# A change to a kernel

A Trainium2 kernel in raw Bass. Each change is traced through the code before it is run; then its result is given, and at the end why.

## The inputs

From the reference program:

~~~python
kernel_name = 'mk_metaformer_d1_conv_nchw256_r4_01f3b1'
~~~

The reference program's inputs, by name, type and shape:

~~~text
x: float32 [8, 64, 32, 32]
L0_conv_Wqkv: float32 [192, 64]
L0_conv_bqkv: float32 [192]
L0_conv_Wout: float32 [64, 64]
L0_conv_bout: float32 [64]
L0_ffn_Wr: float32 [64, 8]
L0_ffn_br: float32 [8]
L0_ffn_W1: float32 [8, 64, 128]
L0_ffn_b1: float32 [8, 128]
L0_ffn_W2: float32 [8, 128, 64]
L0_ffn_b2: float32 [8, 64]
L0_ffn_gamma: float32 [64]
L0_ffn_beta: float32 [64]
~~~

## The kernel

This version passes the check below. Parts that the changes do not touch are left out, as marked.

~~~python
from contextlib import ExitStack
import concourse.bass as bass
from concourse import mybir
from concourse.alu_op_type import AluOpType as ALU
F32 = mybir.dt.float32
F16 = mybir.dt.float16
BF16 = mybir.dt.bfloat16
U32 = mybir.dt.uint32
ACT = mybir.ActivationFunctionType
AX_X = mybir.AxisListType.X
P = 128
B, C, N = 8, 64, 1024
NP = B // 2
CH = N // P
G2 = 2 * CH
HALF = N // 2
HEADS = 8
D = C // HEADS
E, F = 8, 128
TOP = 2
CAPACITY = float(-(-(B * N * 5 // 4) // E))
EPS_C, EPS_T = 1e-6, 1e-5
S_U, S_W = 16.0, 64.0
# ... lines 24 to 36 left out
def build_program(nc, x_tok, x_cha, small, w12, consts, constb, out):
    with ExitStack() as ctx:
        def sb(name, shape, dt=F32):
            return ctx.enter_context(nc.sbuf_tensor(name, shape, dt))
        def sem(name):
            return ctx.enter_context(nc.semaphore(name))
# ... lines 43 to 45 left out
        w12_sb = sb("w12_sb", [P, E * F])
        XT = sb("XT", [P, NP, N])
        X = sb("X", [P, NP, N])
        T = sb("T", [P, NP, N])
# ... lines 50 to 56 stand in the diff
        H = sb("H", [P, 2, 2, N])
        ZS, V, OUT = U, XT, XT
        wTc = sb("wTc", [P, 3 * C + E])
        wvc = sb("wvc", [P, C])
        bqs = sb("bqs", [P, 1])
        w1hl = sb("w1hl", [P, E, 2, F], F16)
        w2c = sb("w2c", [P, E * C])
        b2c = sb("b2c", [P, E])
        bst = sb("bst", [P, 2, 2 * G2, 6])
        cmp1 = sb("cmp1", [P, 2, 4, 2 * G2])
        rt1 = sb("rt1", [P, 2, 2 * G2])
        Gs = sb("Gs", [P, 2, 2 * (P + 2)])
        p1s = sb("p1s", [P, 2, 2, C])
        vbs = sb("vbs", [P, 2, 2, 2, C])
        sm = sb("sm", [P, 2, 2, C])
# ... lines 72 to 74 left out
        A = sb("A", [P, 2, 2, C])
        B1s = sb("B1s", [P, 2, 2, C])
        MTs = sb("MTs", [P, NP, P])
        cbs = sb("cbs", [P, NP])
        RW = sb("RW", [P, 2, HALF])
        cmp2 = sb("cmp2", [P, 2, 4, 2 * G2])
        seed = sb("seed", [P, 2 * G2], U32)
        nwt = sb("nwt", [P, 3, 2 * G2])
        r2 = sb("r2", [P, NP, G2])
        r3 = sb("r3", [P, NP, G2])
        v3 = sb("v3", [P, NP, G2])
        rd = sb("rd", [P, 2, 2, G2])
# ... lines 87 to 93 stand in the diff
        wk = sb("wk", [P, B, TOP])
# ... lines 95 to 99 left out
        def w(name, p0=0, p1=P):
            a, b = OFF_W[name]
            return wsm[p0:p1, a:b]
        def cf(name, p0=0, p1=P):
            a, b = OFF_C[name]
            return cst[p0:p1, a:b]
        def cb(name, p0=0, p1=P):
            a, b = OFF_B[name]
            return cstb[p0:p1, a:b]
# ... lines 109 to 112 left out
        WQ, WK, WR = slice(0, C), slice(C, 2 * C), slice(3 * C, 3 * C + E)
        pA = ctx.enter_context(nc.psum_tensor("pA", [P, N], F32))
        pB = ctx.enter_context(nc.psum_tensor("pB", [P, N], F32))
        pC = ctx.enter_context(nc.psum_tensor("pC", [P, N], F32))
        pS = ctx.enter_context(nc.psum_tensor("pS", [P, HALF], F32))
        pM = ctx.enter_context(nc.psum_tensor("pM", [P, HALF], F32))
# ... lines 119 to 141 stand in the diff
                sp.dma_start(XT[:, p, :], x_tok[:, p, :]).then_inc(s_xt[p], 16)
            for p in range(NP):
                sp.dma_start(X[:, p, :], x_cha[:, p, :]).then_inc(s_x[p], 16)
            sp.dma_start(w12_sb[:, :], w12).then_inc(s_w12, 16)
            for p in range(NP):
                for half, src, done in ((0, HI, s["hi"]), (1, LO, s["lo"])):
                    sp.wait_ge(done, p + 1)
                    for b in range(2):
# ... lines 150 to 159 stand in the diff
            act.dma_start(cst[:, :], consts).then_inc(s_cst, 16)
# ... lines 161 to 167 stand in the diff
            def softmax_exp(g):
                act.wait_ge(s["sms"], g + 1)
                for l in range(2):
                    last = nc.scalar.activation(Ex[:, g, l, :], sm[:, g, l, :], ACT.Exp, bias=nmx[:, g, l:l + 1],
                                                accum_out=ssum[:, g, 0, l:l + 1])
# ... lines 173 to 188 stand in the diff
            def evac_rows(p):
                act.wait_ge(s["row"], p + 1)
                if p >= 2:
                    act.wait_ge(s["mom"], p - 1)
# ... lines 193 to 229 stand in the diff
                act.wait_ge(s["mm1"], 2 * step + b + 1)
                if step >= 2:
                    act.wait_ge(s["mm2"], step - 1)
                nc.scalar.activation(H[:, step % 2, b, :], h_ps[b][:, :], ACT.Gelu,
                                     bias=b1g[:, p % 2, b, k:k + 1],
                                     scale=1.0 / (S_U * S_W)).then_inc(s["gelu"], 1)
            def square_z(p):
# ... lines 237 to 239 left out
                nc.scalar.activation(SQ[:, p % 2, :], ZS[:, p, :], ACT.Square).then_inc(s["sq3"], 1)
            def evac_rows3(p):
                act.wait_ge(s["row3"], p + 1)
                if p >= 2:
                    act.wait_ge(s["mom3"], p - 1)
# ... lines 245 to 261 stand in the diff
        def _(pool):
            count = [0]
            def link(ins):
                count[0] += 1
                ins.then_inc(s["pool"], 1)
# ... lines 267 to 292 stand in the diff
                    pool.wait_ge(s["gelu"], 2 * TOP * (p - 1))
# ... lines 294 to 304 left out
            def gather_w2(p, regs):
                if p >= 2:
                    pool.wait_ge(s["mm2"], TOP * (p - 1))
                    pool.wait_ge(s["c2d"], p - 1)
                for k in range(TOP):
                    for b in range(2):
                        e, wrep = regs[2 * k + b], wk[:, 2 * p + b, k:k + 1]
# ... lines 312 to 317 stand in the diff
            regs = gather_w1(0)
# ... lines 319 to 329 stand in the diff
            def link(ins, between=None):
                count[0] += 1
                ins.then_inc(s["dve"], 1)
                if between:
                    between()
                dve.wait_ge(s["dve"], count[0])
            def rsqrt(v, y, t, q, out, done, between=None):
                link(nc.vector.tensor_scalar(q, v.bitcast(U32), 1, None, ALU.logical_shift_right), between)
                link(nc.vector.tensor_scalar(y.bitcast(U32), q, -1.0, float(0x5F3759DF), ALU.mult, ALU.add), between)
                for n in range(3):
# ... lines 340 to 342 left out
                    to = out if n == 2 else y
                    ins = nc.vector.scalar_tensor_tensor(out=to, in0=t, scalar=1.5, in1=y, op0=ALU.add, op1=ALU.mult)
# ... lines 345 to 348 left out
            def token_stats(i):
                p, g = i // G2, i % G2
# ... lines 351 to 361 stand in the diff
                nc.vector.tensor_tensor(cmp1[:, g, 1, :], ve, vo, ALU.add)
                link(nc.vector.tensor_tensor(cmp1[:, g, 0, :], me, mo, ALU.subtract), between)
                link(nc.vector.tensor_tensor(cmp1[:, g, 2, :], cmp1[:, g, 0, :], cmp1[:, g, 0, :], ALU.mult), between)
                link(nc.vector.scalar_tensor_tensor(out=cmp1[:, g, 1, :], in0=cmp1[:, g, 2, :], scalar=C / 4.0,
                                                    in1=cmp1[:, g, 1, :], op0=ALU.mult, op1=ALU.add), between)
# ... lines 367 to 387 stand in the diff
                                                    scalar=bqs[:, 0:1],
                                                    in1=cf("mask").unsqueeze(1).broadcast_to([P, 2, C]),
# ... lines 390 to 396 stand in the diff
                link(nc.vector.reciprocal(ssum[:, g, 1, :], ssum[:, g, 0, :]))
                nc.vector.tensor_tensor(A[:, g, :, :], Ex[:, g, :, :],
                                        ssum[:, g, 1, :].unsqueeze(2).broadcast_to([P, 2, C]),
# ... lines 400 to 413 stand in the diff
                pm = moments_of(pM)
                nc.vector.tensor_scalar(by_half(cmp2[:, g, 0, cols]), pm[:, 0], 1.0 / S_U, None, ALU.mult)
                nc.vector.tensor_scalar(by_half(cmp2[:, g, 1, cols]), pm[:, 1], 1.0 / S_U ** 2, EPS_T / S_U ** 2,
                                        ALU.mult, ALU.add).then_inc(s["red2"], 1)
            def rstd2(g):
                dve.wait_ge(s["red2"], 2 * (g + 1))
                link(nc.vector.tensor_tensor(cmp2[:, g, 2, :], cmp2[:, g, 0, :], cmp2[:, g, 0, :], ALU.mult))
                link(nc.vector.tensor_tensor(cmp2[:, g, 3, :], cmp2[:, g, 1, :], cmp2[:, g, 2, :], ALU.subtract))
                if g >= 1:
# ... lines 423 to 439 stand in the diff
                last = token_stats(i)
                done_stats[0] += 1
            link(last)
# ... lines 443 to 506 stand in the diff
            dve.wait_ge(s["rexp1"], 1)
# ... lines 508 to 513 left out
            link(nc.vector.tensor_tensor(be(rout[:, 3, :]), be(rout[:, 0, :]),
                                         rsm[:, 5, :].unsqueeze(1).broadcast_to([P, B, E]), ALU.mult))
# ... lines 516 to 535 stand in the diff
            link(nc.vector.reciprocal(wk[:, :, 0], rsm[:, 3, :]))
            nc.vector.tensor_tensor(wk[:, :, 1], wk[:, :, 0], rsm[:, 7, :], ALU.mult).then_inc(s["wkd"], 1)
            def bias2(p):
                dve.wait_ge(s["g2"], 2 * TOP * (p + 1))
                for b in range(2):
                    rows = slice(b * C, (b + 1) * C)
# ... lines 542 to 547 left out
                nc.vector.tensor_scalar(ZS[:, p, :], y_ps[:, :], c2[:, p:p + 1], None, ALU.add).then_inc(s["zs"], 1)
            def rstd3(p):
                dve.wait_ge(s["mom3"], p + 1)
                pm = moments_of(pM)
                nc.vector.tensor_scalar(by_half(v3[:, p, :]), pm[:, 0], EPS_T, None, ALU.add).then_inc(s["red3"], 1)
# ... lines 553 to 555 left out
                else:
                    dve.wait_ge(s["pow3"], p)
                rsqrt(v3[:, p, :], nwt[:, 0, 0:G2], nwt[:, 1, 0:G2], seed[:, 0:G2], r3[:, p, :], s["pow3"])
            def rows3(p):
# ... lines 560 to 605 stand in the diff
                    last = nc.tensor.transpose(ut[:, j * P:(j + 1) * P], UT[:, p, j, 1:P + 1], cf("ident"))
                last.then_inc(s["tb"], 1)
            def att_p1(g):
                pe.wait_ge(s["gs"], g + 1)
# ... lines 610 to 652 stand in the diff
                        last = mm(pM[32 * q:32 * (q + 1), k * 256:(k + 1) * 256], cf("mean2"),
                                  src[:, q * 256:(q + 1) * 256], start=True, stop=True)
                last.then_inc(done, 1)
            def moment_columns(n, rw, done):
                for k in range(n):
# ... lines 658 to 673 stand in the diff
                    last = mm(dst[:, k * P:(k + 1) * P], cb("sel")[0:3 * G2, j * P:(j + 1) * P],
# ... lines 675 to 681 stand in the diff
            def spread3(p, h):
                pe.wait_ge(s["rr3"], p + 1)
                if 2 * p + h >= 1:
                    pe.wait_ge(s["vv"], 2 * p + h)
                spread(rb3, h * CH // 2, CH // 2, p).then_inc(s["rb3"], 1)
# ... lines 687 to 693 left out
            last.then_inc(s["wcp"], 1)
# ... lines 695 to 759 stand in the diff
                    pe.wait_ge(s_st[p], 64)
                for b in range(2):
                    pe.wait_ge(s["g1"], 2 * step + b + 1)
                    if step >= 1:
                        pe.wait_ge(s["gelu"], 2 * (step - 1) + b + 1)
                    for a in range(2):
                        for h in range(2):
                            cols = slice(h * HALF, (h + 1) * HALF)
# ... lines 768 to 770 left out
            def down(step):
# ... lines 772 to 781 left out
                for h in range(2):
                    cols = slice(h * HALF, (h + 1) * HALF)
# ... lines 784 to 786 left out
                last.then_inc(s["mm2"], 1)
# ... lines 788 to 822 stand in the diff
    import numpy as np
# ... lines 824 to 828 left out
    def rows(a):
# ... lines 830 to 873 left out
~~~

## The check

Each version is built for the chip and then run in the instruction-level simulator with its race detector on. The run must end, and the outputs must be finite and agree with the reference within bounds. A version can fail by a data race, a semaphore race, a deadlock, NaN or inf, wrong values, a read of memory that it has not written, or a refusal by the build. The simulator fills memory that was never written with NaN and refuses most reads of bytes that still belong to an earlier tile.

## Change 1, to the kernel above

~~~diff
--- before.py
+++ after.py
@@ -50,7 +50,7 @@
         UT = sb("UT", [P, NP, CH, P + 2])
         U = sb("U", [P, NP, N])
         SQ = sb("SQ", [P, 2, N])
-        UF = sb("UF", [P, 2, N])
+        UF = sb("UF", [P, NP, N])
         HI = sb("HI", [P, NP, N], F16)
         LO = sb("LO", [P, NP, N], F16)
         ST = sb("ST", [P, B, N], F16)
@@ -87,7 +87,11 @@
         R3 = sb("R3", [P, 2, 3, G2], BF16)
         RR = sb("RR", [3 * G2, 2, P], BF16)
         su = sb("su", [P, NP])
-        rout = sb("rout", [P, 6, B * E])
+        wrbd = sb("wrbd", [P, 2 * E])
+        sw = sb("sw", [P, B * E])
+        ones_m = sb("ones_m", [P, P])
+        rout = sb("rout", [P, 4, B * E])
+        rx = sb("rx", [P, 2, (E + 1) * B])
         rsm = sb("rsm", [P, 8, B])
         m8 = sb("m8", [P, B, 8])
         i8 = sb("i8", [P, B, 8], U32)
@@ -119,23 +123,38 @@
         ut, rb, cv = pA, pB, pC
         h_ps, y_ps, rb3 = [pA, pB], pC, pS
         G1 = P + 2
-        ps_g = pS[:, 0:2 * G1]
-        ps_p1 = pS[:, 260:388].rearrange("p (l c) -> p l c", l=2)
-        ps_vb = pS[:, 0:128].rearrange("p (l c) -> p l c", l=2)
-        ps_s = pS[:, 128:256].rearrange("p (l c) -> p l c", l=2)
-        ps_b1, ps_mt, ps_cb = ps_p1, ps_vb, pS[:, 388:390]
-        ps_rt = pM[0:3 * G2, 0:P // 2].bitcast(BF16)
-        ps_lg = [pS[:, 0:NP * E], pC[:, 0:NP * E]]
+        small_bank = [pS, pB]
+        def pair_view(ap):
+            return ap.rearrange("p (l c) -> p l c", l=2)
+        ps_g = [q[:, 0:2 * G1] for q in small_bank]
+        ps_p1 = [pair_view(q[:, 260:388]) for q in small_bank]
+        ps_vb = [pair_view(q[:, 0:128]) for q in small_bank]
+        ps_s = [pair_view(q[:, 128:256]) for q in small_bank]
+        ps_b1, ps_mt, ps_cb = ps_p1, ps_vb, [q[:, 388:390] for q in small_bank]
+        ps_w2 = pB[:, HALF:N]
+        ps_rt2 = pB[0:3 * G2, 0:P].bitcast(BF16)
+        ps_rt3 = pS[0:3 * G2, 0:P // 2].bitcast(BF16)
+        ps_lg = pS[:, 0:B * E]
         s_cst, s_cstb, s_wsm, s_w12 = sem("s_cst"), sem("s_cstb"), sem("s_wsm"), sem("s_w12")
         s_xt = [sem(f"s_xt{p}") for p in range(NP)]
         s_x = [sem(f"s_x{p}") for p in range(NP)]
+        s_ut = [sem(f"s_ut{p}") for p in range(NP)]
         s_st = [sem(f"s_st{p}") for p in range(NP)]
         s_out = [sem(f"s_out{p}") for p in range(NP)]
-        names = ("ones clear wcp wcv ut gram gs tb u p1 p1s s_ps sms exs a_sb b1 b1s mt mts cbs conv t sq row rw mom "
+        names = ("ones clear onesm wrb sw wcp wcv gram gs tb u p1 p1s s_ps sms exs a_sb b1 b1s mt mts cbs conv t sq row rw mom "
                  "v1 v2 pow1 pow2 red2 r3 rt rr rb uf hi lo w1p w1h w1l w2p w2v lg rexp1 rexp2 rexp3 rx1 rx2 rx3 wkd top "
                  "g1 g2 c2d mm1 gelu mm2 zs sq3 row3 rw3 mom3 red3 pow3 s3 rt3 rr3 rb3 vv fin tbeta dve pool").split()
         s = {n: sem("s_" + n) for n in names}
         block = ctx.enter_context(nc.Block())
+        def scale_tokens(engine, queue, p):
+            g, l = p // 2, p % 2
+            queue.wait_ge(s["pow1"], g + 1)
+            queue.wait_ge(s["ones"], 1)
+            engine.tensor_tensor(
+                UT[:, p, :, 1:P + 1].rearrange("p j (b c) -> p j b c", b=2),
+                XT[:, p, :].rearrange("p (j b c) -> p j b c", b=2, c=C),
+                rt1[:, g, l * G2:(l + 1) * G2].rearrange("p (j b) -> p j b", b=2).unsqueeze(3)
+                .broadcast_to([P, CH, 2, C]), ALU.mult).then_inc(s_ut[p], 1)
         @block.sync
         def _(sp):
             for p in range(NP):
@@ -150,10 +169,12 @@
                         sp.dma_start(ST[half * C:(half + 1) * C, 2 * p + b, :],
                                      src[b * C:(b + 1) * C, p, :]).then_inc(s_st[p], 16)
             for p in range(NP):
-                sp.wait_ge(s["fin"], p + 1)
-                sp.dma_start(out[:, p, :], OUT[:, p, :]).then_inc(s_out[p], 16)
+                for h in range(2):
+                    cols = slice(h * HALF, (h + 1) * HALF)
+                    sp.wait_ge(s["fin"], 2 * p + h + 1)
+                    sp.dma_start(out[:, p, cols], OUT[:, p, cols]).then_inc(s_out[p], 16)
             for p in range(NP):
-                sp.wait_ge(s_out[p], 16)
+                sp.wait_ge(s_out[p], 32)
         @block.scalar
         def _(act):
             act.dma_start(wsm[:, :], small).then_inc(s_wsm, 16)
@@ -161,7 +182,7 @@
             act.dma_start(cstb[:, :], constb).then_inc(s_cstb, 16)
             def evac_gram(g):
                 act.wait_ge(s["gram"], g + 1)
-                nc.scalar.copy(Gs[:, g, :], ps_g).then_inc(s["gs"], 1)
+                nc.scalar.copy(Gs[:, g, :], ps_g[g]).then_inc(s["gs"], 1)
             def evac_u(p):
                 act.wait_ge(s["tb"], p + 1)
                 nc.scalar.copy(U[:, p, :], ut[:, :]).then_inc(s["u"], 1)
@@ -173,16 +194,16 @@
                 last.then_inc(s["exs"], 1)
             def evac_b1(g):
                 act.wait_ge(s["b1"], g + 1)
-                nc.scalar.copy(B1s[:, g, :, :], ps_b1).then_inc(s["b1s"], 1)
+                nc.scalar.copy(B1s[:, g, :, :], ps_b1[g]).then_inc(s["b1s"], 1)
             def evac_mt(g):
                 act.wait_ge(s["mt"], g + 1)
                 act.wait_ge(s["clear"], 1)
                 for b in range(2):
                     rows = slice(b * C, (b + 1) * C)
-                    last = nc.scalar.copy(MTs[rows, 2 * g:2 * g + 2, rows], ps_mt[rows, :, :])
+                    last = nc.scalar.copy(MTs[rows, 2 * g:2 * g + 2, rows], ps_mt[g][rows, :, :])
                 last.then_inc(s["mts"], 1)
             def square_t(p):
-                act.wait_ge(s["t"], p + 1)
+                act.wait_ge(s["t"], 2 * p + 2)
                 if p >= 2:
                     act.wait_ge(s["row"], p - 1)
                 nc.scalar.activation(SQ[:, p % 2, :], T[:, p, :], ACT.Square).then_inc(s["sq"], 1)
@@ -193,37 +214,42 @@
                 nc.scalar.copy(RW[:, p % 2, :], pM[:, :]).then_inc(s["rw"], 1)
             def round_hi(p):
                 act.wait_ge(s["uf"], p + 1)
-                nc.scalar.copy(HI[:, p, :], UF[:, p % 2, :]).then_inc(s["hi"], 1)
+                nc.scalar.copy(HI[:, p, :], UF[:, p, :]).then_inc(s["hi"], 1)
+            act.wait_ge(s["wcp"], 1)
+            nc.scalar.mul(wTc[:, WQ], pS[:, 0:C], D ** -0.5)
+            nc.scalar.copy(wTc[:, C:3 * C + E], pS[:, C:3 * C + E])
+            nc.scalar.mul(bqs[:, :], w("bq"), D ** -0.5)
+            nc.scalar.copy(b2c[:, :], pS[:, 260:260 + E])
+            nc.scalar.copy(wvc[:, :], pS[:, 300:300 + C]).then_inc(s["wcv"], 1)
             evac_gram(0)
             evac_u(0)
             evac_u(1)
             softmax_exp(0)
             evac_b1(0)
             evac_mt(0)
+            evac_gram(1)
+            evac_u(2)
             square_t(0)
-            evac_gram(1)
+            evac_u(3)
             square_t(1)
-            evac_u(2)
-            evac_u(3)
+            softmax_exp(1)
             evac_rows(0)
-            evac_rows(1)
-            softmax_exp(1)
             evac_b1(1)
             evac_mt(1)
+            evac_rows(1)
+            act.wait_ge(s["w1p"], 1)
+            nc.scalar.mul(w1hl[:, :, 0, :], pA[:, :].rearrange("p (e f) -> p e f", e=E), S_W).then_inc(s["w1h"], 1)
             square_t(2)
             square_t(3)
             evac_rows(2)
-            round_hi(0)
             evac_rows(3)
-            round_hi(1)
-            act.wait_ge(s["w1p"], 1)
-            nc.scalar.mul(w1hl[:, :, 0, :], pA[:, :].rearrange("p (e f) -> p e f", e=E), S_W).then_inc(s["w1h"], 1)
-            round_hi(2)
-            round_hi(3)
-            for n in (1, 2, 3):
+            act.wait_ge(s["w2p"], 1)
+            nc.scalar.copy(w2c[:, :], ps_w2).then_inc(s["w2v"], 1)
+            for p in range(NP):
+                round_hi(p)
+            for n, src, dst in ((1, rout[:, 1, :], rout[:, 2, :]), (2, rx[:, 0, :], rx[:, 1, :]),
+                                (3, rsm[:, 6, :], rsm[:, 7, :])):
                 act.wait_ge(s[f"rx{n}"], 1)
-                src = {1: rout[:, 1, :], 2: rout[:, 4, :], 3: rsm[:, 6, :]}[n]
-                dst = {1: rout[:, 2, :], 2: rout[:, 5, :], 3: rsm[:, 7, :]}[n]
                 nc.scalar.activation(dst, src, ACT.Exp).then_inc(s[f"rexp{n}"], 1)
             def gelu(p, k, b):
                 step = TOP * p + k
@@ -245,17 +271,18 @@
                 nc.scalar.copy(RW[:, p % 2, 0:HALF // 2], pM[:, 0:HALF // 2]).then_inc(s["rw3"], 1)
             def add_beta(p):
                 nc.scalar.activation(T[:, p, :], T[:, p, :], ACT.Identity, bias=w("beta")).then_inc(s["tbeta"], 1)
-            for p in range(NP):
-                act.wait_ge(s["g1"], 2 * TOP * (p + 1))
-                gelu(p, 0, 0)
-                gelu(p, 0, 1)
-                if p >= 1:
+            for step in range(TOP * NP):
+                p, k = step // TOP, step % TOP
+                if k == 0 and p >= 2:
+                    evac_rows3(p - 2)
+                act.wait_ge(s["g1"], 2 * (step + 1))
+                gelu(p, k, 0)
+                gelu(p, k, 1)
+                if k == 1 and p >= 1:
                     square_z(p - 1)
-                gelu(p, 1, 0)
-                gelu(p, 1, 1)
-                if p >= 1:
-                    evac_rows3(p - 1)
-                add_beta(p)
+                if k == 0:
+                    add_beta(p)
+            evac_rows3(NP - 2)
             square_z(NP - 1)
             evac_rows3(NP - 1)
         @block.gpsimd
@@ -267,26 +294,25 @@
                 pool.wait_ge(s["pool"], count[0])
             nc.gpsimd.memset(UT[:, :, :, 0:P + 2:P + 1], 1.0).then_inc(s["ones"], 1)
             nc.gpsimd.memset(MTs[:, :, :], 0.0).then_inc(s["clear"], 1)
-            def split3(p, src, used, done):
-                if p >= 2:
-                    pool.wait_ge(used, p - 1)
-                b = p % 2
-                link(nc.gpsimd.tensor_copy(R3[:, b, 0, :], src))
-                link(nc.gpsimd.tensor_tensor(rd[:, b, 0, :], src, R3[:, b, 0, :], ALU.subtract))
-                link(nc.gpsimd.tensor_copy(R3[:, b, 1, :], rd[:, b, 0, :]))
-                link(nc.gpsimd.tensor_tensor(rd[:, b, 1, :], rd[:, b, 0, :], R3[:, b, 1, :], ALU.subtract))
-                nc.gpsimd.tensor_copy(R3[:, b, 2, :], rd[:, b, 1, :]).then_inc(done, 1)
+            def split3(b, n, src, done):
+                to = slice(b, b + n)
+                link(nc.gpsimd.tensor_copy(R3[:, to, 0, :], src))
+                link(nc.gpsimd.tensor_tensor(rd[:, to, 0, :], src, R3[:, to, 0, :], ALU.subtract))
+                link(nc.gpsimd.tensor_copy(R3[:, to, 1, :], rd[:, to, 0, :]))
+                link(nc.gpsimd.tensor_tensor(rd[:, to, 1, :], rd[:, to, 0, :], R3[:, to, 1, :], ALU.subtract))
+                nc.gpsimd.tensor_copy(R3[:, to, 2, :], rd[:, to, 1, :]).then_inc(done, 1)
+            def scale1(p):
+                scale_tokens(nc.gpsimd, pool, p)
             def low(p):
                 pool.wait_ge(s["uf"], p + 1)
                 pool.wait_ge(s["hi"], p + 1)
-                nc.gpsimd.tensor_tensor(LO[:, p, :], UF[:, p % 2, :], HI[:, p, :],
+                nc.gpsimd.tensor_tensor(LO[:, p, :], UF[:, p, :], HI[:, p, :],
                                         ALU.subtract).then_inc(s["lo"], 1)
-            for g in range(2):
+            def split_group(g):
                 pool.wait_ge(s["pow2"], g + 1)
-                for l in range(2):
-                    split3(2 * g + l, r2[:, 2 * g + l, :], s["rt"], s["r3"])
-                for l in range(2):
-                    low(2 * g + l)
+                if g >= 1:
+                    pool.wait_ge(s["rt"], g)
+                split3(0, 2, r2[:, 2 * g:2 * g + 2, :], s["r3"])
             def gather_w1(p):
                 if p >= 2:
                     pool.wait_ge(s["mm1"], 2 * TOP * (p - 1))
@@ -312,6 +338,20 @@
                         nc.gpsimd.tensor_tensor(b2g[:, p % 2, b, k:k + 1], b2c[:, bass.ds(e, 1)], wrep, ALU.mult)
                         nc.gpsimd.tensor_tensor(w2g[:, p % 2, b, k, :], w2c[:, bass.ds(e * C, C)],
                                                 wrep.broadcast_to([P, C]), ALU.mult).then_inc(s["g2"], 1)
+            nc.gpsimd.memset(ones_m[:, :], 1.0).then_inc(s["onesm"], 1)
+            nc.gpsimd.memset(wrbd[:, :], 0.0).then_inc(s["onesm"], 1)
+            pool.wait_ge(s["onesm"], 2)
+            pool.wait_ge(s["wcv"], 1)
+            for b in range(2):
+                rows = slice(b * C, (b + 1) * C)
+                nc.gpsimd.tensor_copy(wrbd[rows, b * E:(b + 1) * E], wTc[rows, WR]).then_inc(s["wrb"], 1)
+                pool.wait_ge(s["wrb"], b + 1)
+            scale1(1)
+            scale1(3)
+            split_group(0)
+            split_group(1)
+            low(0)
+            low(1)
             pool.wait_ge(s["w1l"], 1)
             pool.wait_ge(s["w2v"], 1)
             pool.wait_ge(s["top"], 1)
@@ -319,11 +359,17 @@
             pool.wait_ge(s["wkd"], 1)
             gather_w2(0, regs)
             gather_w2(1, gather_w1(1))
+            low(2)
+            low(3)
             for p in range(NP):
-                pool.wait_ge(s["pow3"], p + 1)
-                split3(p, r3[:, p, :], s["rt3"], s["s3"])
                 if p + 2 < NP:
                     gather_w2(p + 2, gather_w1(p + 2))
+                pool.wait_ge(s["pow3"], p + 1)
+                if p >= 2:
+                    pool.wait_ge(s["rt3"], p - 1)
+                else:
+                    pool.wait_ge(s["rt"], 2)
+                split3(p % 2, 1, r3[:, p:p + 1, :], s["s3"])
         @block.vector
         def _(dve):
             count = [0]
@@ -351,11 +397,11 @@
                 if g == 0:
                     dve.wait_ge(s_xt[p], 16)
                 return nc.vector.bn_stats(bst[:, p // 2, i % (2 * G2), :], XT[:, p, g * C:(g + 1) * C])
-            done_stats = [0]
+            done_stats, last_stats = [0], [None]
             def more_stats():
-                for _ in range(2):
+                for _ in range(1):
                     if done_stats[0] < B * CH:
-                        token_stats(done_stats[0])
+                        last_stats[0] = token_stats(done_stats[0])
                         done_stats[0] += 1
             def variance1(g, between=None):
                 me, ve, mo, vo = (bst[:, g, :, i] for i in (1, 2, 4, 5))
@@ -367,21 +413,15 @@
                 link(nc.vector.tensor_scalar(cmp1[:, g, 3, :], cmp1[:, g, 1, :], 1.0 / C, EPS_C, ALU.mult,
                                              ALU.add), between)
             def scale1(p):
-                g, l = p // 2, p % 2
-                dve.wait_ge(s["pow1"], g + 1)
-                nc.vector.tensor_tensor(
-                    UT[:, p, :, 1:P + 1].rearrange("p j (b c) -> p j b c", b=2),
-                    XT[:, p, :].rearrange("p (j b c) -> p j b c", b=2, c=C),
-                    rt1[:, g, l * G2:(l + 1) * G2].rearrange("p (j b) -> p j b", b=2).unsqueeze(3)
-                    .broadcast_to([P, CH, 2, C]), ALU.mult).then_inc(s["ut"], 1)
+                scale_tokens(nc.vector, dve, p)
             def att_p1(g):
                 dve.wait_ge(s["p1"], g + 1)
                 bk = w("bk").unsqueeze(1).broadcast_to([P, 2, C])
-                link(nc.vector.scalar_tensor_tensor(out=vbs[:, g, 0, :, :], in0=bk, scalar=float(N), in1=ps_vb,
+                link(nc.vector.scalar_tensor_tensor(out=vbs[:, g, 0, :, :], in0=bk, scalar=float(N), in1=ps_vb[g],
                                                     op0=ALU.mult, op1=ALU.add))
                 for l in range(2):
                     last = nc.vector.scalar_tensor_tensor(
-                        out=p1s[:, g, l, :], in0=w("bk"), scalar=Gs[:, g, l * G1:l * G1 + 1], in1=ps_p1[:, l, :],
+                        out=p1s[:, g, l, :], in0=w("bk"), scalar=Gs[:, g, l * G1:l * G1 + 1], in1=ps_p1[g][:, l, :],
                         op0=ALU.mult, op1=ALU.add)
                 last.then_inc(s["p1s"], 1)
                 link(nc.vector.scalar_tensor_tensor(out=vbs[:, g, 1, :, :], in0=vbs[:, g, 0, :, :],
@@ -390,7 +430,7 @@
                                                     op0=ALU.mult, op1=ALU.add))
             def att_scores(g):
                 dve.wait_ge(s["s_ps"], g + 1)
-                link(nc.vector.tensor_tensor(sm[:, g, :, :], vbs[:, g, 1, :, :], ps_s, ALU.add))
+                link(nc.vector.tensor_tensor(sm[:, g, :, :], vbs[:, g, 1, :, :], ps_s[g], ALU.add))
                 nc.vector.tensor_reduce(nmx[:, g, :], sm[:, g, :, :], AX_X, ALU.max, negate=True).then_inc(s["sms"], 1)
             def att_probs(g):
                 dve.wait_ge(s["exs"], g + 1)
@@ -400,14 +440,16 @@
                                         ALU.mult).then_inc(s["a_sb"], 1)
             def att_bias(g):
                 dve.wait_ge(s["mts"], g + 1)
-                nc.vector.tensor_tensor(cbs[:, 2 * g:2 * g + 2], w("bout").broadcast_to([P, 2]), ps_cb,
+                nc.vector.tensor_tensor(cbs[:, 2 * g:2 * g + 2], w("bout").broadcast_to([P, 2]), ps_cb[g],
                                         ALU.add).then_inc(s["cbs"], 1)
             def residual1(p):
-                dve.wait_ge(s["conv"], p + 1)
                 dve.wait_ge(s["cbs"], p // 2 + 1)
                 dve.wait_ge(s_x[p], 16)
-                nc.vector.scalar_tensor_tensor(out=T[:, p, :], in0=cv[:, :], scalar=cbs[:, p:p + 1], in1=X[:, p, :],
-                                               op0=ALU.add, op1=ALU.add).then_inc(s["t"], 1)
+                for h in range(2):
+                    cols = slice(h * HALF, (h + 1) * HALF)
+                    dve.wait_ge(s["conv"], 2 * p + h + 1)
+                    nc.vector.scalar_tensor_tensor(out=T[:, p, cols], in0=cv[:, cols], scalar=cbs[:, p:p + 1],
+                                                   in1=X[:, p, cols], op0=ALU.add, op1=ALU.add).then_inc(s["t"], 1)
             def read_moments(p):
                 dve.wait_ge(s["mom"], p + 1)
                 g, cols = p // 2, slice(p % 2 * G2, (p % 2 + 1) * G2)
@@ -423,17 +465,14 @@
                     dve.wait_ge(s["pow2"], g)
                 rsqrt(cmp2[:, g, 3, :], nwt[:, 0, :], nwt[:, 1, :], seed[:, :],
                       r2[:, 2 * g:2 * g + 2, :].rearrange("p l g -> p (l g)"), s["pow2"])
-            def rows2(p):
-                dve.wait_ge(s["rt"], p + 1)
-                if p >= 2:
-                    dve.wait_ge(s["rb"], p - 1)
-                nc.vector.tensor_copy(RR[:, p % 2, :], ps_rt).then_inc(s["rr"], 1)
+            def rows2(g):
+                dve.wait_ge(s["rt"], g + 1)
+                if g >= 1:
+                    dve.wait_ge(s["rb"], 2 * g)
+                nc.vector.tensor_copy(RR[:, :, :].rearrange("p l n -> p (l n)"), ps_rt2).then_inc(s["rr"], 1)
             def normal2(p):
                 dve.wait_ge(s["rb"], p + 1)
-                if p >= 2:
-                    dve.wait_ge(s["hi"], p - 1)
-                    dve.wait_ge(s["lo"], p - 1)
-                nc.vector.scalar_tensor_tensor(out=UF[:, p % 2, :], in0=T[:, p, :], scalar=1.0, in1=rb[:, :],
+                nc.vector.scalar_tensor_tensor(out=UF[:, p, :], in0=T[:, p, :], scalar=1.0, in1=rb[:, :],
                                                op0=ALU.mult, op1=ALU.mult,
                                                accum_out=su[:, p:p + 1]).then_inc(s["uf"], 1)
             for i in range(2 * G2):
@@ -443,64 +482,58 @@
             variance1(0, more_stats)
             rsqrt(cmp1[:, 0, 3, :], nwt[:, 0, :], nwt[:, 1, :], seed[:, :], rt1[:, 0, :], s["pow1"], more_stats)
             scale1(0)
-            scale1(1)
             while done_stats[0] < B * CH:
                 more_stats()
-            dve.wait_ge(s["wcp"], 1)
-            nc.vector.tensor_scalar(wTc[:, WQ], pS[:, 0:C], D ** -0.5, None, ALU.mult)
-            nc.vector.tensor_copy(wTc[:, C:3 * C + E], pS[:, C:3 * C + E])
-            nc.vector.tensor_scalar(bqs[:, :], w("bq"), D ** -0.5, None, ALU.mult)
-            nc.vector.tensor_copy(b2c[:, :], pS[:, 260:260 + E])
-            link(nc.vector.tensor_copy(wvc[:, :], pS[:, 300:300 + C]))
-            nc.vector.memset(ps_g, 0.0).then_inc(s["wcv"], 1)
-            variance1(1)
-            rsqrt(cmp1[:, 1, 3, :], nwt[:, 0, :], nwt[:, 1, :], seed[:, :], rt1[:, 1, :], s["pow1"])
-            att_p1(0)
+            link(last_stats[0])
+            hooks = [0]
+            def attention_hook():
+                hooks[0] += 1
+                if hooks[0] == 6:
+                    att_p1(0)
+            variance1(1, attention_hook)
+            rsqrt(cmp1[:, 1, 3, :], nwt[:, 0, :], nwt[:, 1, :], seed[:, :], rt1[:, 1, :], s["pow1"], attention_hook)
             scale1(2)
             att_scores(0)
-            scale1(3)
             att_probs(0)
             att_bias(0)
             residual1(0)
             residual1(1)
             att_p1(1)
+            att_scores(1)
+            att_probs(1)
             read_moments(0)
-            att_scores(1)
-            read_moments(1)
-            att_probs(1)
-            rstd2(0)
             att_bias(1)
             residual1(2)
-            rows2(0)
             residual1(3)
-            rows2(1)
-            normal2(0)
-            read_moments(2)
-            normal2(1)
-            read_moments(3)
-            rstd2(1)
+            read_moments(1)
             dve.wait_ge(s["w1p"], 1)
             dve.wait_ge(s["w1h"], 1)
             nc.vector.scalar_tensor_tensor(out=w1hl[:, :, 1, :], in0=pA[:, :].rearrange("p (e f) -> p e f", e=E),
                                            scalar=S_W, in1=w1hl[:, :, 0, :], op0=ALU.mult,
                                            op1=ALU.subtract).then_inc(s["w1l"], 1)
-            dve.wait_ge(s["w2p"], 1)
-            nc.vector.tensor_copy(w2c[:, :], cv[:, 0:E * C]).then_inc(s["w2v"], 1)
-            rows2(2)
-            rows2(3)
+            rstd2(0)
+            read_moments(2)
+            rows2(0)
+            normal2(0)
+            read_moments(3)
+            rstd2(1)
+            normal2(1)
+            rows2(1)
             normal2(2)
             normal2(3)
             def be(ap):
                 return ap.rearrange("p (b e) -> p b e", e=E)
             def over_e(ap):
                 return ap.unsqueeze(2).broadcast_to([P, B, E])
+            dve.wait_ge(s["uf"], NP)
+            dve.wait_ge(s["wrb"], 2)
+            nc.vector.tensor_tensor(sw[:, :].rearrange("p (l e) -> p l e", l=NP),
+                                    wrbd[:, :].unsqueeze(1).broadcast_to([P, NP, 2 * E]),
+                                    su[:, :].unsqueeze(2).broadcast_to([P, NP, 2 * E]), ALU.mult).then_inc(s["sw"], 1)
             dve.wait_ge(s["lg"], 1)
-            for b in range(2):
-                last = nc.vector.scalar_tensor_tensor(out=be(rout[:, 0, :])[:, b:B:2, :], in0=be(ps_lg[b]),
-                                                      scalar=1.0 / (S_U * N),
-                                                      in1=w("br").unsqueeze(1).broadcast_to([P, NP, E]),
-                                                      op0=ALU.mult, op1=ALU.add)
-            link(last)
+            link(nc.vector.scalar_tensor_tensor(out=be(rout[:, 0, :]), in0=be(ps_lg), scalar=1.0 / (S_U * N),
+                                                in1=w("br").unsqueeze(1).broadcast_to([P, B, E]),
+                                                op0=ALU.mult, op1=ALU.add))
             link(nc.vector.tensor_reduce(rsm[:, 0, :], be(rout[:, 0, :]), AX_X, ALU.max))
             nc.vector.tensor_tensor(be(rout[:, 1, :]), be(rout[:, 0, :]), over_e(rsm[:, 0, :]),
                                     ALU.subtract).then_inc(s["rx1"], 1)
@@ -516,20 +549,16 @@
             for i in range(B):
                 last = nc.vector.max(m8[:, i, :], rout[:, 3, i * E:(i + 1) * E])
             link(last)
+            nc.vector.tensor_tensor(rx[:, 0, B * E:], m8[:, :, 1], m8[:, :, 0], ALU.subtract)
+            nc.vector.tensor_tensor(be(rx[:, 0, 0:B * E]), be(rout[:, 3, :]),
+                                    m8[:, :, 0:1].broadcast_to([P, B, E]), ALU.subtract).then_inc(s["rx2"], 1)
             for i in range(B):
                 last = nc.vector.max_index(i8[:, i, :], m8[:, i, :], rout[:, 3, i * E:(i + 1) * E])
             last.then_inc(s["top"], 1)
-            nc.vector.tensor_tensor(be(rout[:, 4, :]), be(rout[:, 3, :]),
-                                    m8[:, :, 0:1].broadcast_to([P, B, E]), ALU.subtract).then_inc(s["rx2"], 1)
-            dve.wait_ge(s["top"], 1)
-            dve.wait_ge(s["rx2"], 1)
             dve.wait_ge(s["rexp2"], 1)
-            link(nc.vector.reduce_sum(rsm[:, 0, :], be(rout[:, 5, :]), AX_X))
+            link(nc.vector.reduce_sum(rsm[:, 0, :], be(rx[:, 1, 0:B * E]), AX_X))
             link(nc.vector.reciprocal(rsm[:, 1, :], rsm[:, 0, :]))
-            for i in range(B):
-                last = nc.vector.max(m8[:, i, :], rout[:, 5, i * E:(i + 1) * E])
-            link(last)
-            link(nc.vector.tensor_scalar(rsm[:, 2, :], m8[:, :, 1], 1.0, None, ALU.subtract))
+            link(nc.vector.tensor_scalar(rsm[:, 2, :], rx[:, 1, B * E:], 1.0, None, ALU.subtract))
             nc.vector.tensor_tensor(rsm[:, 6, :], rsm[:, 2, :], rsm[:, 1, :], ALU.mult).then_inc(s["rx3"], 1)
             dve.wait_ge(s["rexp3"], 1)
             link(nc.vector.tensor_scalar(rsm[:, 3, :], rsm[:, 7, :], 1.0, None, ALU.add))
@@ -560,46 +589,51 @@
                 dve.wait_ge(s["rt3"], p + 1)
                 if p >= 2:
                     dve.wait_ge(s["rb3"], 2 * (p - 1))
-                nc.vector.tensor_copy(RR[:, p % 2, :], ps_rt).then_inc(s["rr3"], 1)
-            def finish(p):
-                dve.wait_ge(s["zs"], p + 1)
-                for h in range(2):
-                    dve.wait_ge(s["rb3"], 2 * p + h + 1)
-                    cols = slice(h * HALF, (h + 1) * HALF)
-                    last = nc.vector.tensor_tensor(V[:, p, cols], ZS[:, p, cols], rb3[:, :], ALU.mult)
-                    last.then_inc(s["vv"], 1)
-                dve.wait_ge(s["vv"], 2 * (p + 1))
+                nc.vector.tensor_copy(RR[:, p % 2, :], ps_rt3).then_inc(s["rr3"], 1)
+            def scale_z(p, h):
+                dve.wait_ge(s["rb3"], 2 * p + h + 1)
+                cols = slice(h * HALF, (h + 1) * HALF)
+                nc.vector.tensor_tensor(V[:, p, cols], ZS[:, p, cols], rb3[:, :], ALU.mult).then_inc(s["vv"], 1)
+            def finish(p, h):
+                dve.wait_ge(s["vv"], 2 * p + h + 1)
                 dve.wait_ge(s["tbeta"], p + 1)
-                nc.vector.scalar_tensor_tensor(out=OUT[:, p, :], in0=V[:, p, :], scalar=w("gamma"), in1=T[:, p, :],
-                                               op0=ALU.mult, op1=ALU.add).then_inc(s["fin"], 1)
+                cols = slice(h * HALF, (h + 1) * HALF)
+                nc.vector.scalar_tensor_tensor(out=OUT[:, p, cols], in0=V[:, p, cols], scalar=w("gamma"),
+                                               in1=T[:, p, cols], op0=ALU.mult, op1=ALU.add).then_inc(s["fin"], 1)
             bias2(0)
             bias2(1)
             for p in range(NP):
                 evac_z(p)
+                if p >= 1:
+                    rows3(p - 1)
+                    scale_z(p - 1, 0)
                 rstd3(p)
-                rows3(p)
-                if 1 <= p + 1 < NP - 1:
+                if p >= 1:
+                    scale_z(p - 1, 1)
+                    finish(p - 1, 0)
+                    finish(p - 1, 1)
+                if p + 2 < NP:
                     bias2(p + 2)
-                if p >= 0:
-                    finish(p)
+            rows3(NP - 1)
+            for h in range(2):
+                scale_z(NP - 1, h)
+                finish(NP - 1, h)
         @block.tensor
         def _(pe):
             mm = nc.tensor.matmul
             def half(ap, b):
                 return ap[b * C:(b + 1) * C]
-            def gram(g):
+            def gram(p):
+                g, l = p // 2, p % 2
                 pe.wait_ge(s["ones"], 1)
-                if g >= 1:
-                    pe.wait_ge(s["cbs"], g)
-                for l in range(2):
-                    p = 2 * g + l
-                    pe.wait_ge(s["ut"], p + 1)
-                    for j in range(CH):
-                        last = mm(ps_g[:, l * G1:(l + 1) * G1], UT[:, p, j, 1:P + 1], UT[:, p, j, :],
-                                  start=(j == 0), stop=(j == CH - 1))
-                last.then_inc(s["gram"], 1)
+                pe.wait_ge(s_ut[p], 1)
+                for j in range(CH):
+                    last = mm(ps_g[g][:, l * G1:(l + 1) * G1], UT[:, p, j, 1:P + 1], UT[:, p, j, :],
+                              start=(j == 0), stop=(j == CH - 1))
+                if l:
+                    last.then_inc(s["gram"], 1)
             def transpose_u(p):
-                pe.wait_ge(s["ut"], p + 1)
+                pe.wait_ge(s_ut[p], 1)
                 if p >= 1:
                     pe.wait_ge(s["u"], p)
                 for j in range(CH):
@@ -610,43 +644,42 @@
                 for l in range(2):
                     for b in range(2):
                         c0 = l * G1 + 1 + b * C
-                        mm(half(ps_p1[:, l, :], b), half(Gs[:, g, c0:c0 + C], b), half(wTc[:, WK], b),
+                        mm(half(ps_p1[g][:, l, :], b), half(Gs[:, g, c0:c0 + C], b), half(wTc[:, WK], b),
                            start=True, stop=True)
-                        last = mm(half(ps_vb[:, l, :], b), half(Gs[:, g, l * G1:l * G1 + 1], b).broadcast_to([C, C]),
+                        last = mm(half(ps_vb[g][:, l, :], b), half(Gs[:, g, l * G1:l * G1 + 1], b).broadcast_to([C, C]),
                                   half(wTc[:, WK], b), start=True, stop=True)
                 last.then_inc(s["p1"], 1)
             def att_s(g):
                 pe.wait_ge(s["p1s"], g + 1)
                 for l in range(2):
                     for b in range(2):
-                        last = mm(half(ps_s[:, l, :], b), half(wTc[:, WQ], b), half(p1s[:, g, l, :], b),
+                        last = mm(half(ps_s[g][:, l, :], b), half(wTc[:, WQ], b), half(p1s[:, g, l, :], b),
                                   start=True, stop=True)
                 last.then_inc(s["s_ps"], 1)
             def att_b1(g):
                 pe.wait_ge(s["a_sb"], g + 1)
                 for l in range(2):
                     for b in range(2):
-                        last = mm(half(ps_b1[:, l, :], b), half(A[:, g, l, :], b), half(w("woT"), b),
+                        last = mm(half(ps_b1[g][:, l, :], b), half(A[:, g, l, :], b), half(w("woT"), b),
                                   start=True, stop=True)
                 last.then_inc(s["b1"], 1)
             def att_mt(g):
                 pe.wait_ge(s["b1s"], g + 1)
                 for l in range(2):
                     for b in range(2):
-                        mm(half(ps_mt[:, l, :], b), half(wvc[:, :], b), half(B1s[:, g, l, :], b),
+                        mm(half(ps_mt[g][:, l, :], b), half(wvc[:, :], b), half(B1s[:, g, l, :], b),
                            start=True, stop=True)
-                        last = mm(half(ps_cb[:, l:l + 1], b), half(B1s[:, g, l, :], b), half(w("bv"), b),
+                        last = mm(half(ps_cb[g][:, l:l + 1], b), half(B1s[:, g, l, :], b), half(w("bv"), b),
                                   start=True, stop=True)
                 last.then_inc(s["mt"], 1)
             def conv(p):
                 pe.wait_ge(s["mts"], p // 2 + 1)
                 pe.wait_ge(s["u"], p + 1)
-                if p >= 1:
-                    pe.wait_ge(s["t"], p)
                 for h in range(2):
+                    if p >= 1:
+                        pe.wait_ge(s["t"], 2 * p + h - 1)
                     cols = slice(h * HALF, (h + 1) * HALF)
-                    last = mm(cv[:, cols], MTs[:, p, :], U[:, p, cols], start=True, stop=True)
-                last.then_inc(s["conv"], 1)
+                    mm(cv[:, cols], MTs[:, p, :], U[:, p, cols], start=True, stop=True).then_inc(s["conv"], 1)
             def moment_rows(srcs, done):
                 for k, src in enumerate(srcs):
                     for q in range(4):
@@ -658,16 +691,24 @@
                     last = nc.tensor.transpose(pM[:, k * P:(k + 1) * P], rw[:, k * P:(k + 1) * P], cf("ident"))
                 last.then_inc(done, 1)
             def rows2(p):
-                pe.wait_ge(s["t"], p + 1)
+                pe.wait_ge(s["t"], 2 * p + 2)
                 pe.wait_ge(s["sq"], p + 1)
+                if p >= 1:
+                    pe.wait_ge(s["red2"], p)
                 moment_rows([T[:, p, :], SQ[:, p % 2, :]], s["row"])
             def columns2(p):
                 pe.wait_ge(s["rw"], p + 1)
                 moment_columns(4, RW[:, p % 2, :], s["mom"])
-            def turn(p, ready, done):
-                pe.wait_ge(ready, p + 1)
-                nc.tensor.transpose(ps_rt, R3[:, p % 2, :, :].rearrange("p k g -> p (k g)"),
-                                    cb("identb")).then_inc(done, 1)
+            def turn(dst, l):
+                return nc.tensor.transpose(dst, R3[:, l, :, :].rearrange("p k g -> p (k g)"), cb("identb"))
+            def turn2(g):
+                pe.wait_ge(s["r3"], g + 1)
+                pe.wait_ge(s["cbs"], 2)
+                if g >= 1:
+                    pe.wait_ge(s["rr"], g)
+                for l in range(2):
+                    last = turn(ps_rt2[:, l * P:(l + 1) * P], l)
+                last.then_inc(s["rt"], 1)
             def spread(dst, j0, n, p):
                 for k in range(n):
                     j = j0 + k
@@ -675,7 +716,7 @@
                               RR[:, p % 2, :], start=True, stop=True)
                 return last
             def spread2(p):
-                pe.wait_ge(s["rr"], p + 1)
+                pe.wait_ge(s["rr"], p // 2 + 1)
                 if p >= 1:
                     pe.wait_ge(s["uf"], p)
                 spread(rb, 0, CH, p).then_inc(s["rb"], 1)
@@ -695,65 +736,53 @@
             pe.wait_ge(s["wcv"], 1)
             pe.wait_ge(s_cstb, 16)
             gram(0)
+            gram(1)
             transpose_u(0)
             transpose_u(1)
             att_p1(0)
             att_s(0)
+            gram(2)
             att_b1(0)
+            gram(3)
             att_mt(0)
             conv(0)
+            transpose_u(2)
             conv(1)
-            gram(1)
-            transpose_u(2)
-            rows2(0)
             transpose_u(3)
             att_p1(1)
+            att_s(1)
+            rows2(0)
+            att_b1(1)
             columns2(0)
-            att_s(1)
-            pe.wait_ge(s["red2"], 1)
+            att_mt(1)
+            conv(2)
             rows2(1)
             columns2(1)
-            att_b1(1)
-            att_mt(1)
-            conv(2)
-            pe.wait_ge(s["red2"], 2)
-            turn(0, s["r3"], s["rt"])
-            conv(3)
-            pe.wait_ge(s["rr"], 1)
-            turn(1, s["r3"], s["rt"])
-            spread2(0)
-            pe.wait_ge(s["rr"], 2)
-            rows2(2)
-            columns2(2)
-            pe.wait_ge(s["uf"], 1)
-            spread2(1)
-            pe.wait_ge(s["red2"], 3)
-            rows2(3)
-            columns2(3)
             pe.wait_ge(s_w12, 16)
             pe.wait_ge(s["u"], NP)
             for h in range(2):
                 last = mm(pA[:, h * HALF:(h + 1) * HALF], cf("cend", 0, C), w12_sb[0:C, h * HALF:(h + 1) * HALF],
                           start=True, stop=True)
             last.then_inc(s["w1p"], 1)
-            pe.wait_ge(s["t"], NP)
+            conv(3)
+            rows2(2)
+            columns2(2)
             for e in range(E):
-                last = mm(cv[:, e * C:(e + 1) * C], w12_sb[C:P, e * F:(e + 1) * F], cf("cend", C, P)[:, 0:C],
+                last = mm(ps_w2[:, e * C:(e + 1) * C], w12_sb[C:P, e * F:(e + 1) * F], cf("cend", C, P)[:, 0:C],
                           start=True, stop=True)
             last.then_inc(s["w2p"], 1)
-            pe.wait_ge(s["red2"], 4)
-            turn(2, s["r3"], s["rt"])
-            pe.wait_ge(s["rr"], 3)
-            turn(3, s["r3"], s["rt"])
+            turn2(0)
+            pe.wait_ge(s["w1l"], 1)
+            spread2(0)
+            rows2(3)
+            columns2(3)
+            spread2(1)
+            turn2(1)
             spread2(2)
             spread2(3)
-            pe.wait_ge(s["uf"], NP)
-            pe.wait_ge(s["w2v"], 1)
-            for i in range(B):
-                b = i % 2
-                last = mm(ps_lg[b][:, i // 2 * E:(i // 2 + 1) * E], half(su[:, i // 2:i // 2 + 1], b).broadcast_to([C, P]),
-                          half(wTc[:, WR], b), start=True, stop=True)
-            last.then_inc(s["lg"], 1)
+            pe.wait_ge(s["sw"], 1)
+            pe.wait_ge(s["onesm"], 1)
+            mm(ps_lg, ones_m[:, :], sw[:, :], start=True, stop=True).then_inc(s["lg"], 1)
             def up(step):
                 p, k = step // TOP, step % TOP
                 if k == 0:
@@ -788,35 +817,32 @@
             def rows3(p):
                 pe.wait_ge(s["sq3"], p + 1)
                 if p >= 1:
-                    pe.wait_ge(s["rr3"], p)
+                    pe.wait_ge(s["red3"], p)
                 moment_rows([SQ[:, p % 2, :]], s["row3"])
             def columns3(p):
                 pe.wait_ge(s["rw3"], p + 1)
                 moment_columns(2, RW[:, p % 2, :], s["mom3"])
             def turn3(p):
-                pe.wait_ge(s["red3"], p + 1)
-                turn(p, s["s3"], s["rt3"])
-            for step in range(TOP * NP):
+                pe.wait_ge(s["s3"], p + 1)
+                if p >= 1:
+                    pe.wait_ge(s["vv"], 2 * p)
+                turn(ps_rt3, p % 2).then_inc(s["rt3"], 1)
+            for step in range(TOP * NP + 5):
                 p, odd = step // TOP, step % TOP
-                up(step)
-                if not odd and p >= 2:
-                    spread3(p - 2, 1)
-                if not odd and p >= 1 + 1:
-                    pass
-                if step >= 1:
+                if step < TOP * NP:
+                    up(step)
+                if not odd and 0 <= p - 2 < NP:
+                    columns3(p - 2)
+                if not odd and p - 3 >= 0:
+                    spread3(p - 3, 0)
+                if 1 <= step <= TOP * NP:
                     down(step - 1)
-                if odd and p >= 1:
+                if odd and p - 2 >= 0:
+                    turn3(p - 2)
+                if odd and 0 <= p - 1 < NP:
                     rows3(p - 1)
-                    columns3(p - 1)
-                    turn3(p - 1)
-                    spread3(p - 1, 0)
-            spread3(NP - 2, 1)
-            down(TOP * NP - 1)
-            rows3(NP - 1)
-            columns3(NP - 1)
-            turn3(NP - 1)
-            spread3(NP - 1, 0)
-            spread3(NP - 1, 1)
+                if not odd and p - 3 >= 0:
+                    spread3(p - 3, 1)
 def kernel(x, L0_conv_Wqkv, L0_conv_bqkv, L0_conv_Wout, L0_conv_bout, L0_ffn_Wr, L0_ffn_br, L0_ffn_W1, L0_ffn_b1,
            L0_ffn_W2, L0_ffn_b2, L0_ffn_gamma, L0_ffn_beta):
     import ml_dtypes
~~~

### Trace

1. The hunks, in order.
 - UF grows to NP slots.
 - wrbd, sw, ones_m, rx added; rout loses two rows.
 - PSUM views: ps_g, ps_p1, ps_vb, ps_s and ps_cb exist in pS and in pB bank 0. ps_w2 is pB[:, 512:1024], ps_rt2 is pB columns 0..127, ps_rt3 and ps_lg are in pS.
 - scale_tokens is shared by DVE and Pool, with semaphores s_ut[p].
 - Output DMA by halves: fin reaches 8, s_out reaches 32.
 - ACT: weight copies from pS, a new order, w2c copied from ps_w2.
 - Pool: wrbd, scale1(1) and scale1(3), grouped splits.
 - DVE: hooks in rsqrt, halved residual1, the sw product, rx, halved finish.
 - PE: gram by p, conv by halves, turn2 by group, a new order, a new step loop.

2. Weight copies move to ACT. Does any reader get them early? ACT waits `wcp` 1 and its last copy raises `wcv`. PE waits `wcv`, DVE reads bqs behind `p1`, and Pool waits `wcv` before reading wTc and, later, b2c. The removed DVE memset of ps_g leaves all 260 columns written by gram with start at j == 0, one group finished before the next starts. This closes.

3. scale_tokens on Pool: who orders the XT loads? Pool waits `pow1` g+1. DVE raised that after bn_stats on both p of the group, each behind `s_xt[p]`. `ones` is waited for as well. Operands are SBUF only, legal for Pool. This closes.

4. `link(last_stats[0])`: is that the last bn_stats? B*CH = 64 and 32 are done up front. The between calls of variance1(0) and rsqrt take under 20, so the while loop issues the rest and the link lands on number 63. attention_hook fires att_p1(0) at the sixth link; nested links raise count[0] and the outer wait then uses the larger count, already reached. att_p1(0) needs `p1` 1, which needs gram(1), s_ut[1] and `pow1` 1 only. No cycle.

5. Attention, group 0 in pS: att_s waits p1s, att_b1 waits a_sb, att_mt waits b1s, att_bias waits mts, so ACT, DVE and PE alternate on the bank. Group 1 does the same in pB bank 0. turn2(0) waits `cbs` 2, so ps_cb[1] has been read by then. Closed.

6. conv and residual by halves: conv(1) h=0 waits t 1, h=1 waits t 2; conv(3) waits 5 and 6. residual1(p) h raises t to 2p+h+1. The counts match, and DVE on one pC bank beside PE on the other is allowed. square_t waits 2p+2. Correct.

7. Order across queues, middle part. PE conv(3) needs t 6, from residual1(2). rows2(2) needs red2 2, from read_moments(1), which follows residual1(3) and therefore conv(3). ACT square_t(2), square_t(3) and evac_rows(2) are fed in turn. No deadlock up to here.

8. ps_w2. PE writes pB[:, 512:1024] and raises `w2p`. ACT does `evac_rows(2)`, `evac_rows(3)`, then `act.wait_ge(s["w2p"], 1)` and `nc.scalar.copy(w2c[:, :], ps_w2)`. Does PE keep off that bank until `w2v`? After w2p the queue holds turn2(0), a wait on `w1l`, spread2(0), rows2(3), columns2(3), spread2(1). spread2 does `spread(rb, 0, CH, p)`; CH = 8 blocks of 128 fill rb columns 0..1023. The context line reads `ut, rb, cv = pA, pB, pC`, so rb is all of pB, ps_w2 included. The waits in spread2 are `rr` p//2+1 and, for p >= 1, `uf` p. The removed line `pe.wait_ge(s["w2v"], 1)` has no substitute before it.

9. Consequence for w2c. evac_rows(3) needs `row` 4, raised by rows2(3), which follows spread2(0) on PE. So w2 is already overwritten when ACT reads it, on every schedule. Then columns2(3) needs only `rw` 4, raised by evac_rows(3), the instruction just before the copy. spread2(1) adds `rr` 1 and `uf` 1, both met without the copy. PE's write of pB bank 1 and ACT's read of it have no ordering edge. The Trainium skill's PSUM page calls two engines in one bank and quadrant at once a collision. This is a data race.

10. turn2(1) into ps_rt2, pB bank 0. Could DVE still read rb there? turn2(1) waits `r3` 2, `cbs` 2 and `rr` 1. `r3` 2 comes from Pool split_group(1) after `pow2` 2, raised by DVE rstd2(1), and DVE issues normal2(1) after rstd2(1). normal2(1) reads rb[:, :] after `rb` 2, raised by spread2(1) directly before turn2(1). No wait on `uf` 2 stands between. PE writes the first 128 words of bank 0 in partitions 0..47 while normal2(1) may read them: a second unordered pair. `pe.wait_ge(s["w1l"], 1)` guards pA, which spread2 does not touch.

11. Does a deadlock come before these? DVE runs rstd2(0), read_moments(2), rows2(0), normal2(0), read_moments(3), rstd2(1), normal2(1), rows2(1). mom 3 precedes turn2(0) on PE, rt 1 precedes spread2(0), mom 4 precedes spread2(1). Pool split_group(1) needs rt 1 only. All are met.

12. Router: sw index l*16 + b*8 + e equals (2l+b)*8 + e, the be layout, and wrbd is zero off its block, so the all-ones matmul gives each image's logits. `onesm` 2 is implied through wrb and sw. rx: 64 + 8 columns, both written before rx2. Fine.

13. Tail, briefly: fin 2p+h+1 matches the DMA halves; the loop runs 13 steps, and spread3(3, 0) and spread3(3, 1) both fall on step 12. SBUF grows by about 10 KiB; the total cannot be formed from the printed lines.

14. Weighing: the overwritten w2c would give wrong values at the output, but the race detector meets the unordered pB accesses first (spread2(1) against the ACT copy, turn2(1) against normal2(1)). No edge covers either pair on any schedule. The forecast is a data race on PSUM.

Verdict before the run: it fails with a data race (chance of passing: 4 in 100).

### Result

The version failed with a data race.

~~~text
PsumBankConflict: PSUM bank conflict (core 0): Activation READ(pB) and the earlier DVE READ(pB) both use PSUM bank 3, partitions 0-31, and nothing orders them: the earlier instruction is DVE instruction #146 and engine Activation is only synchronized with DVE instructions through #145.
Prior Instruction I-1164 : DVE TensorScalarPtr wait:S[s_rb]>=1 out=[dt.float32@UF_set:[[4096, 128], [1, 1024]], dt.float32@su_set:[[4, 128], [1, 1]]] in=[dt.float32@T_set:[[4096, 128], [1, 1024]], 1, dt.float32@pB_set:[[1024, 128], [1, 1024]]] op0=AluOpType.mult reverse0=False op1=AluOpType.mult reverse1=False apply_transpose=False is_tensor_scalar_addr=False is_scalar_tensor_tensor=True is_tensor_tensor_scan=False negate_second_output=False  update:S[s_uf]++1
Current Instruction I-169 : ACT TensorCopy wait:S[s_w2p]>=1 out=[dt.float32@w2c_set:[[512, 128], [1, 512]]] in=[dt.float32@pB_set+512:[[1024, 128], [1, 512]]]  update:S[s_w2v]++1
~~~

## Trying a fix

Steps 8 and 9 found it. The pair is `normal2(0)` (I-1164, `s_rb`>=1, all 1024 columns of pB) and the w2c copy (I-169, `s_w2p`>=1, pB+512), meeting in bank 3. spread2(0) must follow `w2v`, with the copy before evac_rows(3). Step 10 needs `uf` 2 in turn2(1).

~~~diff
--- before.py
+++ after.py
@@ -243,7 +243,7 @@
             square_t(3)
             evac_rows(2)
-            evac_rows(3)
             act.wait_ge(s["w2p"], 1)
             nc.scalar.copy(w2c[:, :], ps_w2).then_inc(s["w2v"], 1)
+            evac_rows(3)
             for p in range(NP):
                 round_hi(p)
@@ -707,4 +707,5 @@
                 if g >= 1:
                     pe.wait_ge(s["rr"], g)
+                    pe.wait_ge(s["uf"], 2 * g)
                 for l in range(2):
                     last = turn(ps_rt2[:, l * P:(l + 1) * P], l)
@@ -774,4 +775,5 @@
             turn2(0)
             pe.wait_ge(s["w1l"], 1)
+            pe.wait_ge(s["w2v"], 1)
             spread2(0)
             rows2(3)
~~~

The copy now needs only `row` 3 and `w2p`, both raised before spread2(0), so the `w2v` wait cannot close a cycle and every later access to bank 3 follows the copy. `uf` 2 comes from normal2(1), which needs only `rb` 2 from spread2(1), issued before turn2(1). No count or space changes. The remaining risk is a second fault in the router or the rearranged tail, which the first run never reached and whose lines are partly left out. Chance of passing: 77 in 100.

The patched version passed the check.

The pass confirms the cause. The patch cures the reported fault with the `w2v` wait and the moved copy, and keeps the change's layout; it was not run on a chip. The wait alone would deadlock: the copy would stand behind evac_rows(3), which needs `row` 4 from rows2(3), behind spread2(0) on PE. The `uf` 2 wait was not tested alone. "needs only `row` 3 and `w2p`": evac_rows(2) also waits `mom` 1, and square_t(3) ahead of it waits `t` 8, which DVE raises before the `rr` 1 that spread2(0) already waits for, so there is still no cycle. "needs only `rb` 2": DVE first waits `mom` 4.

## Why change 1 failed

The Trainium skill's PSUM page forbids two engines in one bank and quadrant at once, read against read included. The change puts ps_w2 in a bank that rb also fills, and nothing makes spread2(0), and so normal2(0), follow the w2c copy. Before the change rb was on pB too, but the w2 transposes went to cv, where DVE itself copied them out, and `pe.wait_ge(s["w2v"], 1)` held the router matmuls.

A chip would be harmed: ACT would copy spread data as w2 on every schedule, and colliding reads return wrong data.

The trace in hindsight. The forecast was right, by the real cause: step 8 found that rb covers ps_w2, and step 9 that ACT copies too late.

Step 14, "the race detector meets the unordered pB accesses first (spread2(1) against the ACT copy": the pair reported is DVE normal2(0) against that copy, both reads, which no step names.

Step 11, "Pool split_group(1) needs rt 1 only": it also waits `pow2` 2, as step 10 has it.

Step 13, "about 10 KiB": the printed buffers add 8192 + 64 + 256 + 512 - 512 + 576 = 9088 bytes.

Step 4's "under 20" rests partly on left-out lines of rsqrt. Its "only" is too narrow: `p1` 1 also needs `wcv` 1, `s_ut[0]`, `gs` 1 and, through transpose_u(1), `u` 1; none of these needs a later DVE instruction, so there is still no cycle.

The second pair of step 10, turn2(1) against normal2(1), did not show in the result; the patched version orders it by `uf` 2.

To carry over. When a change moves a PSUM view to another bank, list every alias of that bank, and check that the queue writing the next alias waits for the last reader of the moved view, here `w2v`. Readers on two engines in one bank and quadrant need an order as well.
